# Convolution pipeline on GpSimd beside the recurrence, its Vector tail, and the output-store thresholds

A Trainium2 kernel in raw Bass, reviewed for correctness before it was run.

## The reference

~~~python
import numpy as np
import jax
import jax.numpy as jnp
def _softmax(x, axis=-1):
    return jax.nn.softmax(x, axis=axis)
def _gelu(x):
    return jax.nn.gelu(x, approximate=True)
def _silu(x):
    return jax.nn.silu(x)
def _sigmoid(x):
    return jax.nn.sigmoid(x)
def _layernorm(x, axis=-1, eps=1e-05):
    m = jnp.mean(x, axis=axis, keepdims=True)
    v = jnp.var(x, axis=axis, keepdims=True)
    return (x - m) / jnp.sqrt(v + eps)
def _scatter_add(tgt, idx, src, axis=0):
    return tgt.at[idx].add(src)
def _segment_sum(src, seg, n):
    return jax.ops.segment_sum(src, seg, n)
kernel_name = 'mk_cond_resid_d4_seqx_r4_20ee24'
def setup_inputs(seed: int=0):
    np.random.seed(seed)
    _w = jnp.asarray
    def _rec_inputs():
        import jax
        import jax.numpy as jnp
        _rk = jax.random.key(seed)
        x = -0.0003929 + 0.9999 * jax.random.normal(jax.random.fold_in(_rk, 1), (4, 512, 512), jnp.float32)
        _lenS = 512 - jax.random.randint(jax.random.fold_in(_rk, 7), (4,), 0, max(1, 512 // 4) + 1, jnp.int32)
        _lenS2 = 512 - jax.random.randint(jax.random.fold_in(_rk, 8), (4,), 0, max(1, 512 // 4) + 1, jnp.int32)
        cond_2048 = 0.00782532 + 1.00527 * jax.random.normal(jax.random.fold_in(_rk, 11), (4, 512), jnp.float32)
        return (x, cond_2048)
    x, cond_2048 = _rec_inputs()
    def _L0_cond_setup():
        import jax, jax.numpy as jnp
        import numpy as np
        HEADS = 16
        EPS = 1e-06
        def _rms_norm(x, g):
            xf = x.astype(jnp.float32)
            y = xf * jax.lax.rsqrt(jnp.mean(xf * xf, axis=-1, keepdims=True) + EPS)
            return y.astype(x.dtype) * g
        key = jax.random.key(seed)
        ks = jax.random.split(key, 6)
        b, n, dim, emb_dim = (4, 512, 512, 512)
        d_head = dim // HEADS
        return {'x': jax.random.normal(ks[0], (b, n, dim), jnp.float32), 'emb': jax.random.normal(ks[1], (b, 1, emb_dim), jnp.float32), 'W_emb': jax.random.normal(ks[2], (emb_dim, 2 * dim), jnp.float32) * emb_dim ** (-0.5), 'b_emb': jnp.zeros((2 * dim,), jnp.float32), 'g_norm': jnp.ones((dim,), jnp.float32), 'W_qkv': jax.random.normal(ks[3], (dim, 3 * dim), jnp.float32) * dim ** (-0.5), 'g_q': jnp.ones((d_head,), jnp.float32), 'g_k': jnp.ones((d_head,), jnp.float32), 'W_out': jax.random.normal(ks[4], (dim, dim), jnp.float32) * dim ** (-0.5)}
    _L0_cond_all = _L0_cond_setup()
    _L0_cond_in = {k: v for k, v in _L0_cond_all.items() if k in ('W_emb', 'b_emb', 'g_norm', 'W_qkv', 'g_q', 'g_k', 'W_out')}
    del _L0_cond_all
    def _L1_cond_setup():
        import jax, jax.numpy as jnp
        import numpy as np
        B, T, D = (16, 128, 512)
        key = jax.random.key(seed)
        k0, k1, k2, k3 = jax.random.split(key, 4)
        scale = 1.0 / np.sqrt(D)
        return {'initial_state': jax.random.normal(k0, (B, D), jnp.float32), 'inputs': jax.random.normal(k1, (B, T, D), jnp.float32), 'W_ih': jax.random.normal(k2, (D, 3 * D), jnp.float32) * scale, 'W_hh': jax.random.normal(k3, (D, 3 * D), jnp.float32) * scale, 'b_ih': jnp.zeros((3 * D,), jnp.float32), 'b_hh': jnp.zeros((3 * D,), jnp.float32)}
    _L1_cond_all = _L1_cond_setup()
    _L1_cond_in = {k: v for k, v in _L1_cond_all.items() if k in ('W_ih', 'W_hh', 'b_ih', 'b_hh')}
    del _L1_cond_all
    def _L2_cond_setup():
        import jax, jax.numpy as jnp
        import numpy as np
        key = jax.random.key(seed)
        k1, k2 = jax.random.split(key)
        B, T, C, K = (4, 1024, 512, 4)
        x = jax.random.normal(k1, (B, T, C), dtype=jnp.float32)
        w = jax.random.normal(k2, (K, 1, C), dtype=jnp.float32) * 0.1
        return {'x': x, 'w': w}
    _L2_cond_all = _L2_cond_setup()
    _L2_cond_in = {k: v for k, v in _L2_cond_all.items() if k in ()}
    del _L2_cond_all
    def _L3_cond_setup():
        import jax, jax.numpy as jnp
        import numpy as np
        key = jax.random.key(seed)
        k1, k2, k3 = jax.random.split(key, 3)
        B, L, D, K = (4, 1024, 512, 4)
        x = jax.random.normal(k1, (B, L, D), dtype=jnp.float32)
        w = jax.random.normal(k2, (K, 1, D), dtype=jnp.float32) * 0.1
        b = jax.random.normal(k3, (D,), dtype=jnp.float32) * 0.1
        return {'x': x, 'w': w, 'b': b}
    _L3_cond_all = _L3_cond_setup()
    _L3_cond_in = {k: v for k, v in _L3_cond_all.items() if k in ('b',)}
    del _L3_cond_all
    return {'x': x, 'cond_2048': cond_2048, 'L0_cond_W_emb': _L0_cond_in['W_emb'], 'L0_cond_b_emb': _L0_cond_in['b_emb'], 'L0_cond_g_norm': _L0_cond_in['g_norm'], 'L0_cond_W_qkv': _L0_cond_in['W_qkv'], 'L0_cond_g_q': _L0_cond_in['g_q'], 'L0_cond_g_k': _L0_cond_in['g_k'], 'L0_cond_W_out': _L0_cond_in['W_out'], 'L1_cond_W_ih': _L1_cond_in['W_ih'], 'L1_cond_W_hh': _L1_cond_in['W_hh'], 'L1_cond_b_ih': _L1_cond_in['b_ih'], 'L1_cond_b_hh': _L1_cond_in['b_hh'], 'L3_cond_b': _L3_cond_in['b']}
def reference(x, cond_2048, L0_cond_W_emb, L0_cond_b_emb, L0_cond_g_norm, L0_cond_W_qkv, L0_cond_g_q, L0_cond_g_k, L0_cond_W_out, L1_cond_W_ih, L1_cond_W_hh, L1_cond_b_ih, L1_cond_b_hh, L3_cond_b):
    import jax
    import jax.numpy as jnp
    def _L0_cond_ref(x, emb, W_emb, b_emb, g_norm, W_qkv, g_q, g_k, W_out):
        import jax, jax.numpy as jnp
        import numpy as np
        HEADS = 16
        EPS = 1e-06
        def _rms_norm(x, g):
            xf = x.astype(jnp.float32)
            y = xf * jax.lax.rsqrt(jnp.mean(xf * xf, axis=-1, keepdims=True) + EPS)
            return y.astype(x.dtype) * g
        b, n, dim = x.shape
        h = HEADS
        d = dim // h
        scale_shift = emb @ W_emb + b_emb
        scale, shift = jnp.split(scale_shift, 2, axis=-1)
        xn = _rms_norm(x, g_norm) * (1.0 + scale) + shift
        qkv = xn @ W_qkv
        qkv = qkv.reshape(b, n, 3, h, d)
        q, k, v = jnp.moveaxis(qkv, 2, 0)
        q = jnp.swapaxes(q, 1, 2)
        k = jnp.swapaxes(k, 1, 2)
        v = jnp.swapaxes(v, 1, 2)
        q = _rms_norm(q, g_q)
        k = _rms_norm(k, g_k)
        logits = jnp.einsum('bhqd,bhkd->bhqk', q, k) * d ** (-0.5)
        attn = jax.nn.softmax(logits, axis=-1)
        o = jnp.einsum('bhqk,bhkd->bhqd', attn, v)
        o = jnp.swapaxes(o, 1, 2).reshape(b, n, dim)
        return o + o @ W_out
    def _L1_cond_ref(initial_state, inputs, W_ih, W_hh, b_ih, b_hh):
        import jax, jax.numpy as jnp
        import numpy as np
        B, T, D = (16, 128, 512)
        def cell(h, x):
            gi = x @ W_ih + b_ih
            gh = h @ W_hh + b_hh
            i_r, i_z, i_n = jnp.split(gi, 3, axis=-1)
            h_r, h_z, h_n = jnp.split(gh, 3, axis=-1)
            r = jax.nn.sigmoid(i_r + h_r)
            z = jax.nn.sigmoid(i_z + h_z)
            n = jnp.tanh(i_n + r * h_n)
            h_new = (1.0 - z) * n + z * h
            return (h_new, h_new)
        xs = jnp.swapaxes(inputs, 0, 1)
        _, hs = jax.lax.scan(cell, initial_state, xs)
        return jnp.swapaxes(hs, 0, 1)
    def _L2_cond_ref(x, w):
        import jax, jax.numpy as jnp
        import numpy as np
        K = w.shape[0]
        C = x.shape[-1]
        y = jax.lax.conv_general_dilated(x, w, window_strides=(1,), padding=[(K - 1, 0)], dimension_numbers=('NHC', 'HIO', 'NHC'), feature_group_count=C)
        return y
    def _L3_cond_ref(x, w, b):
        import jax, jax.numpy as jnp
        import numpy as np
        K = w.shape[0]
        D = x.shape[-1]
        y = jax.lax.conv_general_dilated(x, w, window_strides=(1,), padding=[(K - 1, 0)], feature_group_count=D, dimension_numbers=('NWC', 'WIO', 'NWC'))
        return y + b
    x = x + _L0_cond_ref(x, cond_2048[:, None, :], L0_cond_W_emb, L0_cond_b_emb, L0_cond_g_norm, L0_cond_W_qkv, L0_cond_g_q, L0_cond_g_k, L0_cond_W_out)
    x = x + _L1_cond_ref(cond_2048, x, L1_cond_W_ih, L1_cond_W_hh, L1_cond_b_ih, L1_cond_b_hh)
    x = x + _L2_cond_ref(x, cond_2048[:, None, :])
    x = x + _L3_cond_ref(x, cond_2048[:, None, :], L3_cond_b)
    return x
_drawn_inputs = setup_inputs
def setup_inputs(seed=0):
    import zlib
    import numpy as np
    out = dict(_drawn_inputs(seed))
    spreads = {'L0_cond_b_emb': (0.0, 0.1),
     'L0_cond_g_norm': (1.0, 0.2),
     'L0_cond_g_q': (1.0, 0.6),
     'L0_cond_g_k': (1.0, 0.6),
     'L1_cond_b_ih': (0.0, 0.329),
     'L1_cond_b_hh': (0.0, 0.53)}
    factors = {'L3_cond_b': 8.0}
    for name, (base, spread) in spreads.items():
        noise = np.random.default_rng([zlib.crc32(name.encode()), seed]).standard_normal(out[name].shape)
        drawn = base * np.exp(spread * noise) if base else spread * noise
        out[name] = jnp.asarray(drawn.astype(out[name].dtype))
    for name, factor in factors.items():
        out[name] = (out[name] * factor).astype(out[name].dtype)
    return out
~~~

## The kernel before

This version passed the check below.

Parts that the change does not touch are left out, as marked.

~~~python
import math
import concourse.bass as bass
from concourse import mybir
from contextlib import ExitStack
F32 = mybir.dt.float32
BF16 = mybir.dt.bfloat16
ALU = mybir.AluOpType
ACT = mybir.ActivationFunctionType
AX = mybir.AxisListType
B, T, D, HEADS = 4, 512, 512, 16
P = 128
C = D // P
NG = 4
DH = D // HEADS
TAPS = B
PAD = TAPS - 1
TP = T + PAD
TB = T // P
NI = C * B
EPS = 1e-6
NS = C * B
R_COND, R_GN, R_B3, R_BES, R_BEH, R_BN, R_GQ, R_GK, NR = 0, 4, 5, 6, 7, 8, 9, 10, 11
def build(nc, x, vec, w_emb, w_qk, w_v, w_out, w_rz, w_n, w_hh, b_rz, out):
    with ExitStack() as ctx:
        def sb(name, shape, dt=F32):
            return ctx.enter_context(nc.sbuf_tensor(name, shape, dt))
        def sem(name):
            return ctx.enter_context(nc.semaphore(name))
        ps = ctx.enter_context(nc.psum_tensor("ps", [P, 8 * 512], F32))
# ... lines 30 to 34 left out
        arena = sb("arena", [P, 36608])
        def at(first, n):
            return arena[:, first:first + n]
        used = [0]
# ... lines 39 to 55 left out
        NPT = 3
# ... lines 57 to 78 left out
        PQ, PK, SS, OB = 4, 5, 6, 7
# ... lines 80 to 100 left out
        SLOT, RING, HALF = 384, 16, 8
        ring = at(19456, RING * SLOT).rearrange("p (s n) -> p s n", s=RING)
        gi_d = nc.dram_tensor("gi_d", (T // 32, B, 32, 2 * NG, P), F32).ap()
# ... lines 104 to 108 left out
        UNIT = (("n", 0), ("n", 1), (0, 0), (0, 1), ("n", 2), (1, 0), (1, 1), ("n", 3), (2, 0), (2, 1))
        FINAL, LAST_N = (PQ, PK, 0, 1), (SS, OB, PQ, PK)
        def broadcast(v):
            return v.rearrange("(a n) -> a n", a=1).broadcast_to([P, v.shape[0]])
        def gate_of(c):
            return gi_n.rearrange("p (h b c) t -> p h c b t", h=2, c=2)[:, c // 2, c % 2]
        def load_ring(e, half, first, batches=B):
            slots = slice(HALF * half, HALF * half + HALF)
            for g in range(NG):
# ... lines 118 to 129 left out
        NH = NI // 2
        HS = 3 * NH
# ... lines 132 to 143 left out
        RN, RZ, FA, FN = (0, 1), (2, 3), 4, 5
        N_CLEAR = 8
# ... lines 146 to 162 left out
        with nc.Block() as block:
            @block.sync
            def _(e):
                for c in range(0, 2):
                    e.dma_start(seq_cb[:, c, 0, PAD:TP], x[:, c, 0, :]).then_inc(l_x0[c], 16)
                e.dma_start(vecT[:].rearrange("p c r -> p (c r)"), vec).then_inc(l_vec, 16)
                e.wait_ge(l_emb[1], 16)
# ... lines 170 to 172 left out
                for c in range(2, C):
                    e.dma_start(wqk[:, c].rearrange("p s k n -> p (s k n)"), w_qk[:, c, :]).then_inc(l_qk[c], 16)
                e.dma_start(seq_cb[:, :, 1, PAD:TP], x[:, :, 1, :]).then_inc(l_x[0], 16)
                e.dma_start(wout.rearrange("p k n -> p (k n)"), w_out).then_inc(l_out, 16)
                for b in range(2, B):
                    e.dma_start(seq_cb[:, :, b, PAD:TP], x[:, :, b, :]).then_inc(l_x[b - 1], 16)
                e.dma_start(whh[:].rearrange("p k n -> p (k n)"), w_hh).then_inc(s_whh, 16)
                e.wait_ge(p_v, TB * B)
# ... lines 181 to 205 left out
            def _(e):
                def wait(sem_, n):
                    e.wait_ge(sem_, n)
                    e.sem_inc(s_apart, 1)
                def add_shift(b):
                    for c in range(C):
                        wait(d_xn, C * b + c + 1)
                        e.tensor_scalar(xnT[:, c], xnT[:, c], modT[:, 1, c, b:b + 1], 0.0, ALU.add, ALU.add
                                        ).then_inc(g_xn, 1)
                def add_first(n):
                    wait(a_exp, 8 * n + 4)
                    if n:
                        wait(p_sum, n)
                    e.tensor_tensor(acc, pT[:, (4 * n) % NPT], pT[:, (4 * n + 1) % NPT], ALU.add).then_inc(g_acc, 1)
                def add_third(n):
                    wait(g_acc, 3 * n + 1)
                    wait(a_exp, 8 * n + 6)
                    e.tensor_tensor(acc, acc, pT[:, (4 * n + 2) % NPT], ALU.add).then_inc(g_acc, 1)
                def add_last(n):
                    wait(g_acc, 3 * n + 2)
                    wait(a_exp, 8 * n + 8)
                    e.tensor_tensor(acc, acc, pT[:, (4 * n + 3) % NPT], ALU.add).then_inc(g_acc, 1)
                e.memset(ident[:], 0.0).then_inc(g_const, 1)
                wait(g_const, 1)
                e.affine_select(out=ident[:], in_=ident[:], compare_op=ALU.not_equal, fill=1.0, base=0,
                                pattern=[[-1, P]], channel_multiplier=1).then_inc(g_const, 1)
                e.memset(seq[:, :, 0:PAD], 0.0).then_inc(g_const, 1)
                for n in range(NS):
                    add_first(n)
# ... lines 235 to 240 left out
            def _(e):
                def squares_x(b):
# ... lines 243 to 245 left out
                    for c in range(C):
                        if b == 0:
                            e.wait_ge(l_x0[c], 16)
                        e.activation(xsq[:, c], seq_cb[:, c, b, PAD:TP], ACT.Square).then_inc(a_xsq, 1)
                def rms_x(b):
                    e.wait_ge(p_xs, C * b + C)
# ... lines 252 to 295 left out
                for c in range(2, C):
                    e.dma_start(seq_cb[:, c, 0, PAD:TP], x[:, c, 0, :]).then_inc(l_x0[c], 16)
                for k in range(C):
                    e.dma_start(wemb[:, k].rearrange("p q G n -> p (q G n)"), w_emb[:, 2 * D * k:2 * D * k + 2 * D]
# ... lines 300 to 355 left out
            def _(e):
                def scale_x(b):
# ... lines 358 to 362 left out
                    for c in range(C):
                        e.scalar_tensor_tensor(xnT[:, c], seq_cb[:, c, b, PAD:TP], modT[:, 0, c, b:b + 1], rxb,
                                               ALU.mult, ALU.mult).then_inc(d_xn, 1)
                def norm(s, n):
                    g = (gqs[:], vecT[:, 0, R_GK:R_GK + 1])[s]
# ... lines 368 to 378 left out
                def split(n):
# ... lines 380 to 382 left out
                    if n:
                        e.wait_ge(p_top, n)
                    e.tensor_scalar(th[:, :, :, 0], m, -1.0, None, ALU.mult).then_inc(d_hi, 1)
                    e.wait_ge(d_hi, n + 1)
                    e.scalar_tensor_tensor(th[:, :, :, 1], m, -1.0, th[:, :, :, 0], ALU.mult, ALU.subtract
                                           ).then_inc(d_top, 1)
                def heads_out(n):
                    b, c = divmod(n, C)
                    e.wait_ge(a_rsum, n + 1)
                    if b >= 2:
                        e.wait_ge(p_out, C * (b - 1))
                    e.tensor_tensor(oT[:, b % 2, c], bank[OB], rsum, ALU.mult).then_inc(d_o, 1)
                def add_out(n, i):
                    b, c = out_of(n, i)
# ... lines 397 to 399 left out
                def take(u):
# ... lines 401 to 405 left out
                    else:
                        if b == 2 and q == 0:
                            e.wait_ge(g_store[0], P // 32 * 16)
                        part = slice(D * q, D * q + D)
                        e.tensor_tensor(stg[b][:, part], bank[PQ + u % 2], bias_rz[:, part], ALU.add).then_inc(g_take, 1)
                def sum_biases():
                    e.wait_ge(g_bias, 32)
                    e.tensor_tensor(bias_rz, bias_rz, bias_hh, ALU.add).then_inc(g_sum, 1)
                    e.wait_ge(g_sum, 1)
                k = d_const
# ... lines 416 to 427 left out
                e.wait_ge(l_vec, 16)
                e.tensor_scalar(gqs[:], vecT[:, 0, R_GQ:R_GQ + 1], float(DH) ** -0.5, None, ALU.mult).then_inc(k, 1)
                e.wait_ge(p_emb, 1)
                e.transpose(sT[:], bank[PQ][:, 0:256].rearrange("p (q c i) -> p q c i", q=2, c=C)).then_inc(d_turn, 1)
# ... lines 432 to 436 left out
                e.scalar_tensor_tensor(modT[:, 0], modT[:, 0], 1.0, vecT[:, :, R_GN:R_GN + 1].broadcast_to([P, C, B]),
                                       ALU.add, ALU.mult).then_inc(d_mod, 1)
                e.wait_ge(d_mod, 3)
                scale_x(0)
# ... lines 441 to 450 left out
                for c in range(C):
                    d = wout[:, c, P * c:P * c + P]
                    e.tensor_tensor(d, d, ident[:], ALU.add).then_inc(d_wout, 1)
                for c in range(C):
                    items = slice(B * c, B * c + B)
# ... lines 456 to 510 left out
                for q in range(2):
                    part = slice(D * q, D * q + D)
                    e.wait_ge(g_last, q + 1)
                    e.tensor_tensor(stg[B - 1][:, part], bank[2 + q], bias_rz[:, part], ALU.add).then_inc(g_take, 1)
            @block.tensor
            def _(e):
                def product(dst, w, v, start, stop):
                    for g in range(NG):
                        rows = slice(32 * g, 32 * g + 32)
# ... lines 520 to 555 left out
                def norm(s, n):
# ... lines 557 to 566 left out
                    e.wait_ge(a_sq[s], n + 1)
                    product(bank[SS], onesb[:], sqb[:, s], True, True).then_inc(p_norm[s], 1)
                def value_tile(n, i, chunks):
                    b, t = v_of(n, i)
# ... lines 571 to 601 left out
                def scores(n, j):
# ... lines 603 to 612 left out
                    last.then_inc(p_s, 1)
                def gates(first, last):
                    rows = slice(PAD, PAD + P)
                    for p in range(first, last):
# ... lines 617 to 625 left out
                        if b == "n":
                            done = product(bank[PQ + u % 2][:, 0:3 * P], wn[:, k, P * q:P * q + P], seq[:, B * k:B * k + 3, rows],
                                           k == 0, k == C - 1)
                        else:
                            done = product(bank[PQ + u % 2], seq[:, B * k + b, rows], wrz[:, k, D * q:D * q + D],
                                           k == 0, k == C - 1)
                        if k == C - 1:
                            done.then_inc(g_unit, 1)
                def out_last(c, chunks):
                    for k in chunks:
# ... lines 636 to 639 left out
                        if k == C - 1:
                            e.wait_ge(d_o, NS)
                        done = product(bank[FINAL[c]], wout[:, k, P * c:P * c + P], oT[:, (B - 1) % 2, k], k == 0, k == C - 1)
                    if C - 1 in chunks:
                        done.then_inc(p_out, 1)
                def gates_last():
                    rows = slice(PAD, PAD + P)
                    for q in range(2):
                        for k in range(C):
                            if q == 0:
                                e.wait_ge(d_out, C * (B - 1) + k + 1)
                            done = product(bank[2 + q], seq[:, B * k + B - 1, rows], wrz[:, k, D * q:D * q + D], k == 0, k == C - 1)
                        done.then_inc(g_last, 1)
                    for c in range(C):
                        for k in range(C):
                            done = product(bank[LAST_N[c]][:, 0:P], wn[:, k, P * c:P * c + P], seq[:, B * k + B - 1, rows],
                                           k == 0, k == C - 1)
                        done.then_inc(g_n, 1)
                def turn_tops(n):
                    if n + 1 < NS:
                        e.wait_ge(a_ln[1], n + 2)
                    else:
                        e.wait_ge(a_lsum, n - 1)
                    e.wait_ge(d_top, n + 1)
                    for t in range(TB):
                        last = product(bank[SS][:, P * t:P * t + P], top_h[:, t], ident_h[:], True, True)
                    last.then_inc(p_top, 1)
                def shifted(n, j):
# ... lines 668 to 671 left out
                    for g in range(NG):
                        if g % 2 == 0 and n + 1 < NS:
                            e.wait_ge(d_max, 8 * (n + 1) + 2 * j + g // 2 + 1)
                        q = slice(32 * g, 32 * g + 32)
                        e.matmul(bank[g], kT[q, n % 3, P * j:P * j + P], qT[q, n % 3], start=True, stop=False)
                    for g in range(NG):
                        q = slice(32 * g, 32 * g + 32)
                        last = e.matmul(bank[g], ones_h[q, :], mT[q, :], start=False, stop=True)
                        if g % 2:
                            last.then_inc(p_st, 1)
# ... lines 682 to 695 left out
                def sums(n):
                    e.wait_ge(a_top, min(n + 2, NS))
                    if has_x(n + 1):
                        e.wait_ge(a_rx, 2 * ((n + 1) // 4 + 1) + 1)
                    e.wait_ge(g_acc, 3 * n + (3 if n + 1 < NS else 2))
                    terms = [acc] if n + 1 < NS else [acc, pT[:, (4 * n + 3) % NPT]]
                    for i, src in enumerate(terms):
                        for g in range(NG):
                            last = e.matmul(bank[SS][32 * g:32 * g + 32], ones[:, 0:32], src[:, g], start=i == 0,
                                            stop=i + 1 == len(terms))
                    last.then_inc(p_sum, 1)
# ... lines 707 to 775 left out
                        gates(5 * j - 2, 5 * j)
                    shifted(n, j)
                    gates(5 * j, 5 * j + 3)
                turn_tops(n + 1)
                n = NS - 1
                for j in range(4):
                    if j:
                        gates(16 + 5 * j, 19 + 5 * j)
                    weigh_late(n, j)
                    shifted(n, j)
                    if j < 3:
                        gates(19 + 5 * j - (j == 0), 21 + 5 * j)
                gates(34, C * len(UNIT))
                weigh(n, 2)
                weigh(n, 3)
                sums(n)
                for c in (2, 3, 0, 1):
                    out_last(c, range(C - 1))
                for c in range(C):
                    out_last(c, range(C - 1, C))
                gates_last()
        AW, NW = 114, 55
        CW = 2 * NW
        RZ_AT = [min(AW * j, 2 * D - AW) for j in range(-(-2 * D // AW))]
        N_AT = [min(a, T - NW) for a in range(P, T, NW)]
        RZ_BLOCKS = [(g, first) for g in range(P // 32, T // 32) for first in RZ_AT]
        N_BLOCKS = [(first, c, b) for first in N_AT for c in range(C) for b in (0, 2)]
        BODIES = 2 * len(N_BLOCKS)
        NRZ = len(RZ_BLOCKS)
        assert NRZ <= BODIES and 4 * BODIES <= T
        blk = tile([P, 2, AW])
        used[0] = 7168
        a_fixed = tile([P, C, P])
        a_moving = tile([P, C, AW])
        n_fixed = tile([P, 2, P])
        n_moving = tile([P, 2, CW])
        NB, POOL_OPS, END_OPS = 8, 7, 13
        wide = NB * NI
        s_store, s_end = sem("out_store"), sem("s_end")
        def conv_part(i):
            return prd[:, wide * i:wide * i + wide].rearrange("p (i s) -> p i s", s=NB)
        def along(v):
            return v.rearrange("p (i s) -> p i s", s=1).broadcast_to([P, NI, NB])
        def conv_product(e, src, k, t):
            return e.tensor_tensor(conv_part(k), along(tap[:, k]), src[:, :, bass.ds(t + k, NB)], ALU.mult)
        def conv_halves(e):
            return e.tensor_tensor(prd[:, 4 * wide:6 * wide], prd[:, 0:2 * wide], prd[:, 2 * wide:4 * wide], ALU.add)
        stores = [(P * i, P, 4 * j, 4) for i in range(TB - 1) for j in range(4)]
        stores += [(T - P, 64, 0, NI), (T - 64, 32, 0, NI), (T - 32, 32, 0, NI)]
        def store(e, first, n, item, items):
            if first + n < T:
                e.wait_ge(st["s_pool"], POOL_OPS * ((first + n) // NB))
            else:
                e.wait_ge(s_end, END_OPS)
            e.dma_start(out[:, item:item + items, first:first + n], seq[:, item:item + items, first:first + n]).then_inc(s_store, 16)
        with nc.Block() as block:
            @block.sync
            def _(e):
                def bring_rz(q, v):
                    if q >= NRZ:
                        e.sem_inc(s_apair[v], 32)
                        return
                    g, first = RZ_BLOCKS[q]
                    ks = slice(2 * v, 2 * v + 2)
                    if first == 0:
                        e.dma_start(a_fixed[:, ks, :].rearrange("p k (b t) -> p (k b) t", b=B),
                                    seq[:, 2 * B * v:2 * B * v + 2 * B, PAD + 32 * g:PAD + 32 * g + 32]).then_inc(s_apair[v], 16)
                    else:
                        e.sem_inc(s_apair[v], 16)
                    e.dma_start(a_moving[:, ks, :], wrz[:, ks, first:first + AW]).then_inc(s_apair[v], 16)
                def bring_n(r):
                    first, c, b = N_BLOCKS[r // 2]
                    e.dma_start(n_fixed, wn[:, 2 * (r % 2):2 * (r % 2) + 2, P * c:P * c + P]).then_inc(st["s_npair"], 16)
                    for i in range(2):
                        e.dma_start(n_moving[:, i].rearrange("p (b t) -> p b t", b=2),
                                    seq_cb[:, 2 * (r % 2) + i, b:b + 2, PAD + first:PAD + first + NW]).then_inc(st["s_npair"], 16)
                def keep(q):
                    e.wait_ge(st["s_ataken"], q + 2)
                    g, first = RZ_BLOCKS[q]
                    skip = RZ_AT[-2] + AW - first if first == RZ_AT[-1] else 0
                    rows = gi_d[g].rearrange("b t j n -> (b t) (j n)")
                    e.dma_start(rows[:, first + skip:first + AW], blk[:, q % 2, skip:AW]).then_inc(s_kept[q % 2], 16)
                def next_half(first):
                    if first % 32 == 0 and first >= P:
                        done = len(RZ_AT) * (first // 32 - P // 32 + 1)
                        for i in range(2):
                            e.wait_ge(s_kept[i], 16 * (1 + (done + 1 - i) // 2))
                    e.wait_ge(st["s_seed_z"], 2 * (first - HALF))
                    load_ring(e, first // HALF % 2, first)
                for i in range(2):
                    e.sem_inc(s_kept[i], 16)
# ... lines 867 to 894 left out
            def _(e):
                def step(t, u):
                    def count(v):
                        return v if isinstance(v, int) else e.snap(v)
                    half = (count(2 * t + 1), count(2 * t + 2))
                    h4 = count(2 * t + 4)
                    now = count(t + PAD)
                    def turn_rn(h):
                        e.wait_ge(st["s_rn"], half[h])
# ... lines 904 to 911 left out
                    def scan_n(h):
                        e.wait_ge(st["s_sig"], half[h])
                        e.tensor_tensor_scan(pre[:, h], r_d0[:, h], trn[:, h, 1, 0:2 * NH], 0.0,
                                             ALU.mult, ALU.add).then_inc(st["s_pre"], 1)
                    def scan_h(h):
                        e.wait_ge(st["s_tanh"], half[h])
                        e.tensor_tensor_scan(hb[:, 1 - u, h, 0:HS], z_d0[:, h], hb[:, u, h, 1:HS + 1], 0.0,
                                             ALU.mult, ALU.add).then_inc(st["s_h"], 1)
                    turn_rn(0)
                    turn_z(0)
# ... lines 922 to 927 left out
                    e.wait_ge(st["s_h"], h4)
                    x_now = seq[:, :, bass.ds(now, 1)].rearrange("p (h c b) t -> p h c (b t)", h=2, c=2)
                    e.tensor_tensor(x_now, x_now,
                                    hb[:, 1 - u, :, 0:HS].rearrange("p h (b c s) -> p h c b s", c=2, s=3)[:, :, :, :, 2],
                                    ALU.add).then_inc(st["s_x3"], 1)
                def take_rz(q):
                    e.wait_ge(st["s_rzpart"], 2 * q + 2)
                    if q >= NRZ:
                        e.sem_inc(st["s_ataken"], 1)
                        return
                    first = RZ_BLOCKS[q][1]
                    e.wait_ge(s_kept[q % 2], 16 * (1 + q // 2))
                    e.tensor_tensor(blk[:, q % 2], bank[FA][:, 0:AW], bias_rz[:, first:first + AW], ALU.add
                                    ).then_inc(st["s_ataken"], 1)
                def seed_n(r):
                    if r:
                        e.wait_ge(st["s_nfree"], r)
                    c = N_BLOCKS[r][1]
                    e.tensor_copy(bank[FN][:, 0:CW], vecT[:, c, R_BN:R_BN + 1].broadcast_to([P, CW])).then_inc(st["s_nseed"], 2)
                def take_n(r):
                    first, c, b = N_BLOCKS[r]
                    e.wait_ge(st["s_npart"], 2 * r + 2)
                    e.tensor_copy(gate_of(c)[:, b:b + 2, first:first + NW], bank[FN][:, 0:CW].rearrange("p (b t) -> p b t", b=2)
                                  ).then_inc(st["s_nfree"], 1)
                e.wait_ge(st["s_clear"], N_CLEAR)
                e.sem_inc(st["s_h"], 2)
                e.sem_inc(st["s_ataken"], 1)
                seed_n(0)
                for q in range(BODIES):
                    for v in range(4):
                        step(4 * q + v, v % 2)
                        if v == 0 and q and q % 2 == 0:
                            seed_n(q // 2)
                        if v == 2:
                            take_rz(q)
                        if v == 3 and q % 2 == 1:
                            take_n(q // 2)
                with e.Fori(2 * BODIES, T // 2) as it:
                    for v in range(2):
                        step(it * 2 + v, v)
                t, done = T - NB, s_end
                e.wait_ge(st["s_pool"], POOL_OPS * (T // NB - 1))
                e.wait_ge(st["s_x3"], T)
                for k in range(TAPS):
                    conv_product(e, seq, k, t).then_inc(done, 1)
                e.wait_ge(done, 4)
                conv_halves(e).then_inc(done, 1)
                e.wait_ge(done, 5)
                e.tensor_tensor(seq2[:, :, t + PAD:T + PAD], conv_part(4), conv_part(5), ALU.add).then_inc(done, 1)
                e.wait_ge(done, 6)
                for k in range(TAPS):
                    conv_product(e, seq2, k, t).then_inc(done, 1)
                e.wait_ge(done, 10)
                conv_halves(e).then_inc(done, 1)
                e.wait_ge(done, 11)
                e.tensor_tensor(conv_part(6), conv_part(4), conv_part(5), ALU.add).then_inc(done, 1)
                e.wait_ge(done, 12)
                e.tensor_tensor(seq[:, :, t:T], conv_part(6), along(b3x[:]), ALU.add).then_inc(done, 1)
            @block.scalar
            def _(e):
                e.wait_ge(st["s_clear"], N_CLEAR)
                n_in = trn[:, :, 1, 0:2 * NH].rearrange("p h (i s) -> p h i s", s=2)[:, :, :, 1]
                def bring(t):
                    e.activation(n_in, gi_n[:, :, bass.ds(t, 1)].rearrange("p (h i) a -> p h (i a)", h=2), ACT.Copy)
                def seed_rn(h, s):
                    e.activation(bank[RN[h]][:, 0:P].rearrange("p (q n) -> p q n", q=2),
                                 at(19456 + SLOT * s + 64 * h, 512).rearrange("p (q w) -> p q w", q=2)[:, :, 0:64], ACT.Copy).then_inc(st["s_seed_rn"], 1)
                def seed_z(h, s):
                    e.activation(bank[RZ[h]][:, 0:64], ring[:, s, P + 64 * h:P + 64 * h + 64], ACT.Copy
                                 ).then_inc(st["s_seed_z"], 1)
                e.wait_ge(s_ring[0], 16 * NG)
                e.wait_ge(s_first, 16 * NG)
                for h in range(2):
                    seed_rn(h, 0)
                for h in range(2):
                    seed_z(h, 0)
                bring(0)
                with e.Fori(0, T // RING) as it:
                    for v in range(RING):
                        u = v % 2
                        t = it * RING + v
                        s = (v + 1) % RING
                        half = (e.snap(2 * t + 1), e.snap(2 * t + 2))
                        turned = [e.snap(4 * t + i) for i in (1, 2, 3, 4)]
                        following = e.snap(t + 1)
                        def reset(h):
                            e.wait_ge(st["s_tr"], turned[2 * h])
                            e.activation(r_d0[:, h].rearrange("p (i s) -> p i s", s=2)[:, :, 1],
                                         trn[:, h, 0, 0:2 * NH].rearrange("p (i s) -> p i s", s=2)[:, :, 0],
                                         ACT.Sigmoid).then_inc(st["s_sig"], 1)
                        def update(h):
                            e.wait_ge(st["s_tr"], turned[2 * h + 1])
                            e.activation(z_d0[:, h].rearrange("p (i s) -> p i s", s=3)[:, :, 2], trz[:, h, 0:NH],
                                         ACT.Sigmoid)
# ... lines 1022 to 1026 left out
                        if s % HALF == 0:
                            e.wait_ge(s_ring[s // HALF], (it + (1 if s else 2)) * (16 * NG))
                        reset(0)
                        seed_rn(0, s)
# ... lines 1031 to 1040 left out
            def _(e):
                wv = whh[:].rearrange("p c (q G n) -> p c q G n", q=3, G=NG)
                def step(t, u):
                    half = (e.snap(2 * t + 1), e.snap(2 * t + 2))
                    def products(dst, gates, h, k2):
                        n = len(range(3)[gates]) * 64
                        for k in (2 * k2, 2 * k2 + 1):
                            hv = h_of(u, k // 2).rearrange("p (b c) -> p b c", c=2)[:, :, k % 2]
                            for G in range(NG):
                                last = e.matmul(bank[dst[h]][32 * G:32 * G + B, 0:n], hv,
                                                wv[:, k, gates, G, 64 * h:64 * h + 64],
                                                start=False, stop=k2 == 1 and k == C - 1, skip_group_check=True)
                        return last
                    rn, z = slice(0, 3, 2), slice(1, 2)
                    e.wait_ge(st["s_h"], half[0])
# ... lines 1056 to 1068 left out
                def part_rz(v, q):
                    if v == 0:
                        e.wait_ge(st["s_ataken"], e.snap(q + 1))
                    e.wait_ge(s_apair[v], e.snap(q * 32 + 32))
                    for k in (2 * v, 2 * v + 1):
                        for g in range(NG):
                            rows = slice(32 * g, 32 * g + 32)
                            last = e.matmul(bank[FA][rows, 0:AW], a_fixed[:, k, rows], a_moving[:, k, :],
                                            start=k == 0, stop=k == C - 1)
                    last.then_inc(st["s_rzpart"], 1)
                def part_n(q):
                    e.wait_ge(st["s_nseed"], e.snap(q + 1))
                    e.wait_ge(st["s_npair"], e.snap(q * 48 + 48))
                    for k in range(2):
                        for g in range(NG):
                            rows = slice(32 * g, 32 * g + 32)
                            last = e.matmul(bank[FN][rows, 0:CW], n_fixed[:, k, rows], n_moving[:, k, :],
                                            start=False, stop=k == 1, skip_group_check=True)
                    last.then_inc(st["s_npart"], 1)
                e.wait_ge(st["s_clear"], N_CLEAR)
                with e.Fori(0, BODIES) as it:
                    for v in range(4):
                        step(it * 4 + v, v % 2)
                        if v < 2:
                            part_rz(v, it)
                        elif v == 2:
                            part_n(it)
                with e.Fori(2 * BODIES, T // 2) as it:
                    for v in range(2):
                        step(it * 2 + v, v)
            @block.gpsimd
            def _(e):
                e.wait_ge(st["s_clear"], N_CLEAR)
                s = st["s_pool"]
                def wait(sem_, n):
                    e.wait_ge(sem_, n)
                    e.sem_inc(s_apart, 1)
                with e.Fori(0, T // NB - 1) as it:
                    t = e.snap(it * NB)
                    def let_in(m):
                        wait(st["s_x3"], it * NB + NB + m)
                    let_in(0)
                    conv_product(e, seq, 0, t)
                    conv_product(e, seq, 1, t)
                    let_in(1)
                    conv_product(e, seq, 2, t)
                    conv_product(e, seq, 3, t).then_inc(s, 1)
                    let_in(2)
                    wait(s, it * POOL_OPS + 1)
                    conv_halves(e).then_inc(s, 1)
                    let_in(3)
                    wait(s, it * POOL_OPS + 2)
                    e.tensor_tensor(seq2[:, :, bass.ds(it * NB + PAD, NB)], conv_part(4), conv_part(5), ALU.add).then_inc(s, 1)
                    wait(s, it * POOL_OPS + 3)
                    conv_product(e, seq2, 0, t)
                    let_in(4)
                    conv_product(e, seq2, 1, t)
                    conv_product(e, seq2, 2, t)
                    let_in(5)
                    conv_product(e, seq2, 3, t).then_inc(s, 1)
                    let_in(6)
                    wait(s, it * POOL_OPS + 4)
                    conv_halves(e).then_inc(s, 1)
                    let_in(7)
                    wait(s, it * POOL_OPS + 5)
                    e.tensor_tensor(conv_part(6), conv_part(4), conv_part(5), ALU.add).then_inc(s, 1)
                    wait(s, it * POOL_OPS + 6)
                    e.tensor_tensor(seq[:, :, bass.ds(t, NB)], conv_part(6), along(b3x[:]), ALU.add).then_inc(s, 1)
                    wait(s, it * POOL_OPS + 7)
_INS = ['x', 'cond_2048', 'L0_cond_W_emb', 'L0_cond_b_emb', 'L0_cond_g_norm', 'L0_cond_W_qkv', 'L0_cond_g_q',
        'L0_cond_g_k', 'L0_cond_W_out', 'L1_cond_W_ih', 'L1_cond_W_hh', 'L1_cond_b_ih', 'L1_cond_b_hh', 'L3_cond_b']
def kernel(**inputs):
    import numpy as np
    import concourse.bacc as bacc
    from concourse.bass_utils import run_bass_kernel_spmd
    x, cond, W_emb, b_emb, g_norm, W_qkv, g_q, g_k, W_out, W_ih, W_hh, b_ih, b_hh, b3 = [np.asarray(inputs[n]) for n in _INS]
    def rows(w):
        return w.reshape(C, P, -1).transpose(1, 0, 2)
    def by_group(w):
        return w.reshape(-1, w.shape[-1] // D, C, NG, DH).transpose(0, 1, 3, 2, 4).reshape(w.shape)
    def rz_blocks(w):
        return by_group(w).reshape(-1, 2, NG, P).transpose(0, 2, 1, 3).reshape(w.shape)
    def by_feature(v):
        return v.reshape(C, P).T
    def by_head(g):
        return np.broadcast_to(np.tile(g, NG)[:, None], (P, C))
    columns = [by_feature(cond[b]) for b in range(B)] + [by_feature(g_norm), by_feature(b3)]
    columns += [by_feature(b_emb[0:D]), by_feature(b_emb[D:2 * D]), by_feature(b_ih[2 * D:3 * D])]
    columns += [by_head(g_q), by_head(g_k)]
    qk = rows(W_qkv[:, 0:2 * D]).reshape(P, C, 2, C, P).transpose(0, 3, 2, 1, 4)
    laid = {
        "x": x.transpose(2, 0, 1).reshape(C, P, B, T).transpose(1, 0, 2, 3),
        "vec": np.stack(columns, axis=2).reshape(P, C * NR),
        "w_emb": rows(by_group(W_emb)).reshape(P, -1),
        "w_qk": qk.reshape(P, C, -1),
        "w_v": rows(W_qkv[:, 2 * D:3 * D]).reshape(P, -1),
        "w_out": rows(W_out).reshape(P, -1),
        "w_rz": rows(rz_blocks(W_ih[:, 0:2 * D])).reshape(P, -1),
        "w_n": rows(W_ih[:, 2 * D:3 * D]).reshape(P, -1),
        "w_hh": rows(by_group(W_hh)).reshape(P, -1),
        "b_rz": np.concatenate([rz_blocks(b_ih[None, 0:2 * D]), rz_blocks(b_hh[None, 0:2 * D]), by_group(b_hh[None, 2 * D:3 * D])],
                               axis=1)[0],
    }
    nc = bacc.Bacc("TRN2", target_bir_lowering=False, num_devices=1)
    arrays, args = {}, []
    for name, a in laid.items():
        a = np.ascontiguousarray(a)
        arrays[f"in_{name}"] = a
        args.append(nc.dram_tensor(f"in_{name}", a.shape, mybir.dt.from_np(a.dtype), kind="ExternalInput").ap())
    args.append(nc.dram_tensor("out_0", (P, NI, T), F32, kind="ExternalOutput").ap())
    build(nc, *args)
    r = run_bass_kernel_spmd(nc, [arrays], core_ids=[0])
    return r.results[0]["out_0"].reshape(P, C, B, T).transpose(2, 3, 1, 0).reshape(B, T, D)
~~~

## The change

The two causal convolutions run on GpSimd in batches of eight time steps. The change regroups each batch into eight paced stages and carries its last two additions into the following batch, so each wait mostly falls on work that is already done. The Vector engine computes the final eight steps in its own scratch area, starting once GpSimd has written the `seq2` columns it needs. Store thresholds and semaphore totals are restated for the new schedule.

~~~diff
--- before.py
+++ after.py
@@ -808,26 +808,28 @@
         a_fixed = tile([P, C, P])
         a_moving = tile([P, C, AW])
         n_fixed = tile([P, 2, P])
         n_moving = tile([P, 2, CW])
-        NB, POOL_OPS, END_OPS = 8, 7, 13
+        NB, POOL_OPS, END_OPS = 8, 8, 15
         wide = NB * NI
         s_store, s_end = sem("out_store"), sem("s_end")
-        def conv_part(i):
-            return prd[:, wide * i:wide * i + wide].rearrange("p (i s) -> p i s", s=NB)
+        ended = at(6144, 6 * wide)
+        def conv_part(i, held=prd):
+            return held[:, wide * i:wide * i + wide].rearrange("p (i s) -> p i s", s=NB)
         def along(v):
             return v.rearrange("p (i s) -> p i s", s=1).broadcast_to([P, NI, NB])
-        def conv_product(e, src, k, t):
-            return e.tensor_tensor(conv_part(k), along(tap[:, k]), src[:, :, bass.ds(t + k, NB)], ALU.mult)
-        def conv_halves(e):
-            return e.tensor_tensor(prd[:, 4 * wide:6 * wide], prd[:, 0:2 * wide], prd[:, 2 * wide:4 * wide], ALU.add)
+        def conv_product(e, src, k, t, held=prd):
+            return e.tensor_tensor(conv_part(k, held), along(tap[:, k]), src[:, :, bass.ds(t + k, NB)], ALU.mult)
+        def conv_add(e, dst, a, b, held=prd):
+            return e.tensor_tensor(conv_part(dst, held), conv_part(a, held), conv_part(b, held), ALU.add)
         stores = [(P * i, P, 4 * j, 4) for i in range(TB - 1) for j in range(4)]
         stores += [(T - P, 64, 0, NI), (T - 64, 32, 0, NI), (T - 32, 32, 0, NI)]
         def store(e, first, n, item, items):
             if first + n < T:
-                e.wait_ge(st["s_pool"], POOL_OPS * ((first + n) // NB))
+                e.wait_ge(st["s_pool"], POOL_OPS * ((first + n) // NB) + 2)
             else:
                 e.wait_ge(s_end, END_OPS)
+                e.wait_ge(st["s_pool"], POOL_OPS * (T // NB - 1) + 2)
             e.dma_start(out[:, item:item + items, first:first + n], seq[:, item:item + items, first:first + n]).then_inc(s_store, 16)
         with nc.Block() as block:
             @block.sync
             def _(e):
@@ -965,25 +967,26 @@
                 with e.Fori(2 * BODIES, T // 2) as it:
                     for v in range(2):
                         step(it * 2 + v, v)
                 t, done = T - NB, s_end
-                e.wait_ge(st["s_pool"], POOL_OPS * (T // NB - 1))
+                e.wait_ge(st["s_pool"], POOL_OPS * (T // NB - 2) + 5)
                 e.wait_ge(st["s_x3"], T)
-                for k in range(TAPS):
-                    conv_product(e, seq, k, t).then_inc(done, 1)
-                e.wait_ge(done, 4)
-                conv_halves(e).then_inc(done, 1)
-                e.wait_ge(done, 5)
-                e.tensor_tensor(seq2[:, :, t + PAD:T + PAD], conv_part(4), conv_part(5), ALU.add).then_inc(done, 1)
-                e.wait_ge(done, 6)
-                for k in range(TAPS):
-                    conv_product(e, seq2, k, t).then_inc(done, 1)
-                e.wait_ge(done, 10)
-                conv_halves(e).then_inc(done, 1)
-                e.wait_ge(done, 11)
-                e.tensor_tensor(conv_part(6), conv_part(4), conv_part(5), ALU.add).then_inc(done, 1)
-                e.wait_ge(done, 12)
-                e.tensor_tensor(seq[:, :, t:T], conv_part(6), along(b3x[:]), ALU.add).then_inc(done, 1)
+                for src in (seq, seq2):
+                    n = 0 if src is seq else 7
+                    for k in range(TAPS):
+                        conv_product(e, src, k, t, ended).then_inc(done, 1)
+                    e.wait_ge(done, n + 2)
+                    conv_add(e, 4, 0, 1, ended).then_inc(done, 1)
+                    e.wait_ge(done, n + 4)
+                    conv_add(e, 5, 2, 3, ended).then_inc(done, 1)
+                    e.wait_ge(done, n + 6)
+                    if src is seq:
+                        e.tensor_tensor(seq2[:, :, t + PAD:T + PAD], conv_part(4, ended), conv_part(5, ended), ALU.add).then_inc(done, 1)
+                        e.wait_ge(done, n + 7)
+                    else:
+                        conv_add(e, 4, 4, 5, ended).then_inc(done, 1)
+                        e.wait_ge(done, n + 7)
+                        e.tensor_tensor(seq[:, :, t:T], conv_part(4, ended), along(b3x[:]), ALU.add).then_inc(done, 1)
             @block.scalar
             def _(e):
                 e.wait_ge(st["s_clear"], N_CLEAR)
                 n_in = trn[:, :, 1, 0:2 * NH].rearrange("p h (i s) -> p h i s", s=2)[:, :, :, 1]
@@ -1102,40 +1105,56 @@
                 s = st["s_pool"]
                 def wait(sem_, n):
                     e.wait_ge(sem_, n)
                     e.sem_inc(s_apart, 1)
-                with e.Fori(0, T // NB - 1) as it:
-                    t = e.snap(it * NB)
+                def batch(it, t, finish):
                     def let_in(m):
                         wait(st["s_x3"], it * NB + NB + m)
+                    def made(n):
+                        wait(s, it * POOL_OPS + n)
                     let_in(0)
-                    conv_product(e, seq, 0, t)
-                    conv_product(e, seq, 1, t)
+                    if finish:
+                        made(0)
+                        conv_add(e, 6, 6, 7)
+                    conv_product(e, seq, 0, t).then_inc(s, 1)
                     let_in(1)
+                    if finish:
+                        made(1)
+                        e.tensor_tensor(seq[:, :, bass.ds(t - NB, NB)], conv_part(6), conv_part(3), ALU.add)
+                    conv_product(e, seq, 1, t).then_inc(s, 1)
+                    let_in(2)
+                    made(2)
                     conv_product(e, seq, 2, t)
                     conv_product(e, seq, 3, t).then_inc(s, 1)
-                    let_in(2)
-                    wait(s, it * POOL_OPS + 1)
-                    conv_halves(e).then_inc(s, 1)
                     let_in(3)
-                    wait(s, it * POOL_OPS + 2)
-                    e.tensor_tensor(seq2[:, :, bass.ds(it * NB + PAD, NB)], conv_part(4), conv_part(5), ALU.add).then_inc(s, 1)
-                    wait(s, it * POOL_OPS + 3)
+                    made(3)
+                    conv_add(e, 4, 0, 1)
+                    conv_add(e, 5, 2, 3).then_inc(s, 1)
+                    let_in(4)
+                    made(4)
+                    e.tensor_tensor(seq2[:, :, bass.ds(t + PAD, NB)], conv_part(4), conv_part(5), ALU.add).then_inc(s, 1)
+                    let_in(5)
+                    made(5)
                     conv_product(e, seq2, 0, t)
-                    let_in(4)
-                    conv_product(e, seq2, 1, t)
+                    conv_product(e, seq2, 1, t).then_inc(s, 1)
+                    let_in(6)
+                    made(6)
                     conv_product(e, seq2, 2, t)
-                    let_in(5)
-                    conv_product(e, seq2, 3, t).then_inc(s, 1)
-                    let_in(6)
-                    wait(s, it * POOL_OPS + 4)
-                    conv_halves(e).then_inc(s, 1)
+                    e.tensor_tensor(conv_part(6), conv_part(0), along(b3x[:]), ALU.add).then_inc(s, 1)
                     let_in(7)
-                    wait(s, it * POOL_OPS + 5)
-                    e.tensor_tensor(conv_part(6), conv_part(4), conv_part(5), ALU.add).then_inc(s, 1)
-                    wait(s, it * POOL_OPS + 6)
-                    e.tensor_tensor(seq[:, :, bass.ds(t, NB)], conv_part(6), along(b3x[:]), ALU.add).then_inc(s, 1)
-                    wait(s, it * POOL_OPS + 7)
+                    made(7)
+                    conv_product(e, seq2, 3, t)
+                    conv_add(e, 7, 1, 2).then_inc(s, 1)
+                batch(0, 0, False)
+                with e.Fori(1, T // NB - 1) as it:
+                    batch(it, e.snap(it * NB), True)
+                n = POOL_OPS * (T // NB - 1)
+                wait(st["s_x3"], T)
+                wait(s, n)
+                conv_add(e, 6, 6, 7).then_inc(s, 1)
+                wait(s, n + 1)
+                e.tensor_tensor(seq[:, :, T - 2 * NB:T - NB], conv_part(6), conv_part(3), ALU.add).then_inc(s, 1)
+                wait(s, n + 2)
 _INS = ['x', 'cond_2048', 'L0_cond_W_emb', 'L0_cond_b_emb', 'L0_cond_g_norm', 'L0_cond_W_qkv', 'L0_cond_g_q',
         'L0_cond_g_k', 'L0_cond_W_out', 'L1_cond_W_ih', 'L1_cond_W_hh', 'L1_cond_b_ih', 'L1_cond_b_hh', 'L3_cond_b']
 def kernel(**inputs):
     import numpy as np
~~~

## The check

The check is the build for the chip, then a run in the instruction-level simulator with its race detector on. The run must end, and the outputs must be finite and agree with the reference within bounds. The ways it can end:

A. it passes
B. a data race: two accesses to the same memory (SBUF, PSUM or DRAM) that nothing orders, a PSUM bank conflict among them
C. a semaphore race: a wait that different increments can meet, or an increment or clear that is not ordered with a wait and can change what the wait sees
D. deadlock or hang: instructions wait on each other for ever, whether the build finds the cycle, the simulator stops, or the run times out
E. NaN or inf turns up in an output or on the way
F. wrong values: finite, but they differ from the reference by more than the check allows
G. a read of memory that was never written or still holds another tile's data, or an access out of bounds
H. the build refuses the kernel: no space, an operand or instruction that the hardware rules do not allow, or a check of the builder such as low-precision accumulation
I. the chip stops the program with an error

## The review, before the run

**GpSimd counts.** `batch` increments `s_pool` at product 0, product 1, product 3, add 5, the `seq2` write, `seq2` product 1, the part 6 write and the part 7 write. That is eight, equal to `POOL_OPS`. Batch 0 plus `Fori(1, 63)` gives 63 batches, so 504, and the tail raises it to 506. `made(n)` never asks for more than has been issued. The largest `let_in` is 62·8+8+7 = 511, below T = 512.

**Product buffers.**
- Parts 0 and 1 of a new batch are overwritten after `made(0)`, when the previous batch's readers are done.
- Part 3 still holds the previous batch's last product. It is read by the `seq` write in stage 2 and overwritten only after `made(2)`.
- Parts 0 and 1 are written again after `made(5)`, parts 2 and 3 after `made(6)` and `made(7)`. The adds that read them ended at count 4.
- Part 6 is accumulated in stage 1, read in stage 2 after `made(1)`, and rewritten in stage 7.
- Part 7 is read in stage 1 and rewritten in stage 8; its inputs, parts 1 and 2, are complete at counts 6 and 7.
- Batch 0 skips the finish and writes parts 6 and 7 before any read.

**Late output write.** `seq[:, :, bass.ds(t - NB, NB)]` covers columns t-8 to t-1. The current batch reads t to t+10, and the previous batch's reads ended at its count 3. The first looped t is 8, so the offset starts at 0.

**Stores.** Output up to column 8K is written in stage 2 of batch K. The increment sits on the following product of the same in-order engine, and the threshold is 8K+2. For 128 that is 130. The final store waits for 506 and `s_end` 15. The DMA relies on an increment from the instruction after the write, as the old code did for its first three products.

**Vector tail.** It waits for 8·62+5 = 501, the last batch's `seq2` write.
- Vector reads `seq` 504–514 and `seq2` 504–514; GpSimd supplied `seq2` up to 506.
- GpSimd afterwards reads `seq2` 496–506 and writes `seq` 496–503. Vector writes `seq2` 507–514 and `seq` 504–511. These are disjoint.
- GpSimd's reads of `seq` 504–506 ended before count 501, so Vector's last write is ordered.
- `done`: four products, two adds and one write make 7, and the second pass makes 14, with the final write at 15... counted singly, pass two is products 8–11, adds 12 and 13, the in-place add 14, output 15. This equals `END_OPS`. Waits 2, 4, 6, 7, 9, 11, 13 and 14 each name an already issued in-order increment.

**Scratch `ended = at(6144, 6 * wide)`.** It covers columns 6144–6911, below `used[0] = 7168`, so it misses `a_fixed` and its neighbours. The owner of this range is not shown. The width up to 7168 is 1024, which would fit `bias_rz`. That was last read by Vector in `take_rz(107)`, long before the tail. The `wrz` and `wn` reads would also be finished through `s_rzpart` and `s_npart`.

**`prd` size.** `conv_part(7)` needs 8·128 = 1024 columns, while the old code needed only 896. The declaration is not shown and not changed. A 896-column `prd` would be refused or run out of bounds. With this, the two hidden extents deserve the least trust.

**Deadlock.** A store now needs `s_x3` at 8K+9 instead of 8K+7. Sync also feeds the ring, so a store issued right after `next_half(8K)` would block the recurrence. A placement that tight would already have stalled the old version, so slack is likely. Vector's wait for 501 needs `let_in(4)` = 508 steps, all of which precede it.

**Numerics.** Output is (p0+b)+(p1+p2)+p3, the same sum in another order in fp32. Dtypes and shapes are unchanged, and every scratch part is written before it is read.

Chances: A 77%, B 5%, C 1%, D 5%, E 1%, F 3%, G 2%, H 5%, I 1%.

Forecast: A.

## The result

The version passed the check. It also gave the right result on a Trainium2 chip.

## An earlier try

An earlier version of this change failed with a data race:

~~~text
RaceCondition: Single-core race (core 0)
WRITE(arena) without proper synchronization with prior op READ(arena) which is Pool instruction #1008, but this WRITE is only synchronized with Pool instructions through #1004.
Prior Instruction I-17077 :  PL TensorTensor out=[dt.float32@arena_set+35460:[[36608, 128], [1, 128]]] in=[dt.float32@arena_set+34692:[[36608, 128], [1, 128]], dt.float32@b3x_set:[[16, 128], [1, 16], [0, 8]]] op=AluOpType.add  update:S[s_pool]++1
Current Instruction I-15684 : DVE TensorTensor wait:S[s_x3]>=512 out=[dt.float32@arena_set+34692:[[36608, 128], [1, 128]]] in=[dt.float32@tap_set:[[64, 128], [1, 16], [0, 8]], dt.float32@seq_set+504:[[8240, 128], [515, 16], [1, 8]]] op=AluOpType.mult  update:S[s_end]++1
~~~

From that version to this one:

~~~diff
--- before.py
+++ after.py
@@ -806,26 +806,27 @@
         blk = tile([P, 2, AW])
         used[0] = 7168
         a_fixed = tile([P, C, P])
         a_moving = tile([P, C, AW])
         n_fixed = tile([P, 2, P])
         n_moving = tile([P, 2, CW])
         NB, POOL_OPS, END_OPS = 8, 8, 15
         wide = NB * NI
         s_store, s_end = sem("out_store"), sem("s_end")
-        def conv_part(i):
-            return prd[:, wide * i:wide * i + wide].rearrange("p (i s) -> p i s", s=NB)
+        ended = at(6144, 6 * wide)
+        def conv_part(i, held=prd):
+            return held[:, wide * i:wide * i + wide].rearrange("p (i s) -> p i s", s=NB)
         def along(v):
             return v.rearrange("p (i s) -> p i s", s=1).broadcast_to([P, NI, NB])
-        def conv_product(e, src, k, t):
-            return e.tensor_tensor(conv_part(k), along(tap[:, k]), src[:, :, bass.ds(t + k, NB)], ALU.mult)
-        def conv_add(e, dst, a, b):
-            return e.tensor_tensor(conv_part(dst), conv_part(a), conv_part(b), ALU.add)
+        def conv_product(e, src, k, t, held=prd):
+            return e.tensor_tensor(conv_part(k, held), along(tap[:, k]), src[:, :, bass.ds(t + k, NB)], ALU.mult)
+        def conv_add(e, dst, a, b, held=prd):
+            return e.tensor_tensor(conv_part(dst, held), conv_part(a, held), conv_part(b, held), ALU.add)
         stores = [(P * i, P, 4 * j, 4) for i in range(TB - 1) for j in range(4)]
         stores += [(T - P, 64, 0, NI), (T - 64, 32, 0, NI), (T - 32, 32, 0, NI)]
         def store(e, first, n, item, items):
             if first + n < T:
                 e.wait_ge(st["s_pool"], POOL_OPS * ((first + n) // NB) + 2)
             else:
                 e.wait_ge(s_end, END_OPS)
                 e.wait_ge(st["s_pool"], POOL_OPS * (T // NB - 1) + 2)
             e.dma_start(out[:, item:item + items, first:first + n], seq[:, item:item + items, first:first + n]).then_inc(s_store, 16)
@@ -966,31 +967,31 @@
                 with e.Fori(2 * BODIES, T // 2) as it:
                     for v in range(2):
                         step(it * 2 + v, v)
                 t, done = T - NB, s_end
                 e.wait_ge(st["s_pool"], POOL_OPS * (T // NB - 2) + 5)
                 e.wait_ge(st["s_x3"], T)
                 for src in (seq, seq2):
                     n = 0 if src is seq else 7
                     for k in range(TAPS):
-                        conv_product(e, src, k, t).then_inc(done, 1)
+                        conv_product(e, src, k, t, ended).then_inc(done, 1)
                     e.wait_ge(done, n + 2)
-                    conv_add(e, 4, 0, 1).then_inc(done, 1)
+                    conv_add(e, 4, 0, 1, ended).then_inc(done, 1)
                     e.wait_ge(done, n + 4)
-                    conv_add(e, 5, 2, 3).then_inc(done, 1)
+                    conv_add(e, 5, 2, 3, ended).then_inc(done, 1)
                     e.wait_ge(done, n + 6)
                     if src is seq:
-                        e.tensor_tensor(seq2[:, :, t + PAD:T + PAD], conv_part(4), conv_part(5), ALU.add).then_inc(done, 1)
+                        e.tensor_tensor(seq2[:, :, t + PAD:T + PAD], conv_part(4, ended), conv_part(5, ended), ALU.add).then_inc(done, 1)
                         e.wait_ge(done, n + 7)
                     else:
-                        conv_add(e, 4, 4, 5).then_inc(done, 1)
+                        conv_add(e, 4, 4, 5, ended).then_inc(done, 1)
                         e.wait_ge(done, n + 7)
-                        e.tensor_tensor(seq[:, :, t:T], conv_part(4), along(b3x[:]), ALU.add).then_inc(done, 1)
+                        e.tensor_tensor(seq[:, :, t:T], conv_part(4, ended), along(b3x[:]), ALU.add).then_inc(done, 1)
             @block.scalar
             def _(e):
                 e.wait_ge(st["s_clear"], N_CLEAR)
                 n_in = trn[:, :, 1, 0:2 * NH].rearrange("p h (i s) -> p h i s", s=2)[:, :, :, 1]
                 def bring(t):
                     e.activation(n_in, gi_n[:, :, bass.ds(t, 1)].rearrange("p (h i) a -> p h (i a)", h=2), ACT.Copy)
                 def seed_rn(h, s):
                     e.activation(bank[RN[h]][:, 0:P].rearrange("p (q n) -> p q n", q=2),
                                  at(19456 + SLOT * s + 64 * h, 512).rearrange("p (q w) -> p q w", q=2)[:, :, 0:64], ACT.Copy).then_inc(st["s_seed_rn"], 1)
~~~

## Which parts matter

Each of these was run through the same check:

- the change without its part at lines 827 to 830 (from `e.wait_ge(st["s_pool"], POOL_OPS * ((first + n) // NB))`) of the kernel before: failed with a data race ("RaceCondition: Single-core race (core 0) / READ(seq) without proper synchronization with prior op WRITE(seq) which is Pool instruction #308, but this READ is only synchronized with Pool instructions through #305. The current op is SDMA packets on HWDGE queue of SP (qSPDynamicHW) engines 0,1,2,3,4,5,6,7,8,9,10,11,12,13,14,15 (#356 on engine 0). / Prior Instruction I-16984 :  PL TensorTensor out=[dt.float32@seq_set:R[Pool_tmp_16989][[8240, 128], [515, 16], [1, 8]]] in=[dt.float32@arena_set+35460:[[36608, 128], [1, 128]], dt.float32@arena_set+35076:[[36608,")

## Why

**Shared scratch at the end of the run.** The earlier try shows what decides this place. Its Vector tail waited for `POOL_OPS * (T // NB - 2) + 5`, which is 8·62+5 = 501, and then wrote its products into `prd`. The old wait was `POOL_OPS * (T // NB - 1)`, the end of all Pool work in the version before.

The race message names a Vector write at arena+34692. It names a Pool read of the same place, by the add of `b3x` that writes arena+35460. The distance is 768 columns, or six parts of `wide` = 128, so the read is of part 0 and the write is of part 6.

In code order the last batch's next four instructions after the `seq2` write that brings the count to 501 are products 0, 1 and 2 on `seq2`, then the part 6 add. That is the gap from #1004 to #1008 in the message.

The present version gives Vector `ended = at(6144, 6 * wide)`, columns 6144 to 6911. GpSimd keeps `prd`, so the early wait no longer has to protect any scratch part.

**Other memory the early wait covers.** At 501 the last batch has written `seq2` columns 499 to 506, and Vector reads `seq2` from 504.
- GpSimd goes on to read `seq2` 496–506 and to write `seq` 496–503.
- Vector writes `seq2` 507–514 and `seq` 504–511.
- GpSimd's reads of `seq` up to 506 are the four `seq` products, complete at count 499.

None of these overlap without order. A wait one lower, at 500, would leave the `seq2` write unordered with Vector's read; this was not run.

**Stores.** Output columns up to 8K-1 are now finished in stage 2 of batch K. The run without the new thresholds failed with a data race on `seq`: a Pool write #308 against a store ordered only through #305.

The old threshold 8K ends at the last instruction of batch K-1. Batch K then issues `conv_add(e, 6, 6, 7)`, product 0, and the `seq` write, which is three instructions later. The write's inputs in the message, +35460 and +35076, are parts 6 and 3.

Batch 0 has 13 Pool instructions and each later batch 15. Sixteen batches make 238 and thirty-two make 478, so #305 can only be the threshold for `first + n` = 128.

The added 2 reaches the increment of product 1, which follows the `seq` write on the same engine. That run also dropped the wait for 8·63+2 = 506 on the last store. The message does not test that line by itself.

**Parts carried into the next batch.** Part 3 waits for the `seq` write in stage 2. Its next write follows `made(2)`, met by product 1, which comes after that read. After that same `seq` write has read part 6, its next write follows `made(6)`; part 7, read in stage 1, is next written after `made(7)`. Moving product 3 ahead of the finishing write would destroy part 3; not run.

**Counts.** Each batch increments `s_pool` eight times, and 63 batches give 504. The Pool tail adds two. The Vector tail makes seven increments in its first pass and eight in its second, which is `END_OPS` = 15.

**What stays open.** The declaration of `prd` and the former owner of columns 6144–6911 are not shown. Part 7 would lie at 35588–35715, inside the arena's 36608 columns, and the pass shows no conflict in either range. No run isolates the carried parts, the pacing by `let_in`, or the slack on the Sync queue.

## On a chip

The Trainium skill, GPSIMD Engine Reference, says consecutive Pool instructions are not a barrier between the eight Q7 cores, so a Pool instruction that reads partitions another core wrote needs a wait on the writer's semaphore. Several writes here, each looped batch's `seq` write among them, are covered only by a later Pool instruction's increment, a case the page does not treat by name. The code here is elementwise and each output partition reads only its own partition, so no core needs another core's bytes. The reported run on a Trainium2 chip gave the right result, and nothing shown goes beyond that run.

## The review in hindsight

The forecast was right. The deciding steps were the store count ("that is 130") and the check of what GpSimd still touches after count 501. The run without the new thresholds confirms the first.

There is one real gap. The tail section lists only `seq` and `seq2` as memory still in use after 501, and the scratch section checks 6144–6911 against `a_fixed` and its neighbours and asks who owned it before. It never says why Vector must leave `prd`. Counting on from 501 in the last batch reaches `e.tensor_tensor(conv_part(6), conv_part(0), along(b3x[:]), ALU.add)`, a read of the very part Vector's first product would write. That is the race of the earlier try.

Two smaller flaws stand. The phrase "the second pass makes 14" is corrected to 15 in the next breath. The order of addition given under numerics is GpSimd's; the Vector tail adds the bias last.

## What to carry to other kernels

When a wait is lowered so that a second engine starts before the first has finished, list everything the first engine still reads or writes after that count, scratch parts included. Give the second engine its own scratch, and check that the earlier users of that area are finished, or keep the later wait.

When the last operations of a batch move into the next batch, recompute every consumer's threshold, DMA stores included, from the instruction that now does the final write. Here a threshold two increments short was a race.
